# Splitting the completion semaphores of the expert weights' low parts between the Pool and Vector engines, with the waits that read them, and tidying Pool's closing gathers

A Trainium2 kernel in raw Bass, reviewed for correctness before it was run.

## The reference

~~~python
import numpy as np
import jax
import jax.numpy as jnp
def _softmax(x, axis=-1):
    return jax.nn.softmax(x, axis=axis)
def _gelu(x):
    return jax.nn.gelu(x, approximate=True)
def _silu(x):
    return jax.nn.silu(x)
def _sigmoid(x):
    return jax.nn.sigmoid(x)
def _layernorm(x, axis=-1, eps=1e-05):
    m = jnp.mean(x, axis=axis, keepdims=True)
    v = jnp.var(x, axis=axis, keepdims=True)
    return (x - m) / jnp.sqrt(v + eps)
def _scatter_add(tgt, idx, src, axis=0):
    return tgt.at[idx].add(src)
def _segment_sum(src, seg, n):
    return jax.ops.segment_sum(src, seg, n)
kernel_name = 'mk_adj_ffn_d1_adj_r2_e4a65a'
def setup_inputs(seed: int=0):
    np.random.seed(seed)
    _w = jnp.asarray
    def _rec_inputs():
        import jax
        import jax.numpy as jnp
        _gk = jax.random.key(seed)
        x = -0.0005207 + 1.001 * jax.random.normal(jax.random.fold_in(_gk, 1), (4096, 128), jnp.float32)
        _w = (1.0 + jnp.arange(4096, dtype=jnp.float32)) ** (-0.5)
        _w = _w / _w.mean()
        _pij = jnp.clip(0.00195312 * _w[:, None] * _w[None, :], 0.0, 1.0)
        _a = jax.random.uniform(jax.random.fold_in(_gk, 2), (4096, 4096)) < _pij
        _a = jnp.logical_or(_a, jnp.eye(4096, dtype=bool))
        _af = _a.astype(jnp.float32)
        _af = _af * jax.random.uniform(jax.random.fold_in(_gk, 3), (4096, 4096), jnp.float32, 0.05, 1)
        adj = _af
        return (x, adj)
    x, adj = _rec_inputs()
    def _L0_gnn_setup():
        import jax, jax.numpy as jnp
        import numpy as np
        N = 4096
        D = 128
        L = 3
        def _cxin_conv(x, a, eps, W, b):
            ax = a @ x
            h = ax + (1.0 + eps[0]) * ax
            for i in range(L):
                h = jax.nn.relu(h @ W[i].T + b[i])
            return h
        key = jax.random.key(seed)
        ks = jax.random.split(key, 8)
        s = 1.0 / np.sqrt(D)
        return {'x1': jax.random.normal(ks[0], (N, D), jnp.float32), 'x2': jax.random.normal(ks[1], (N, D), jnp.float32), 'G1': jax.random.uniform(ks[2], (N, N), jnp.float32), 'G2': jax.random.uniform(ks[3], (N, N), jnp.float32), 'eps1': jnp.zeros((1,), jnp.float32), 'eps2': jnp.zeros((1,), jnp.float32), 'W1': jax.random.normal(ks[4], (L, D, D), jnp.float32) * s, 'b1': jnp.zeros((L, D), jnp.float32), 'W2': jax.random.normal(ks[5], (L, D, D), jnp.float32) * s, 'b2': jnp.zeros((L, D), jnp.float32), 'Wm': jax.random.normal(ks[6], (D, 2 * D), jnp.float32) * (1.0 / np.sqrt(2 * D)), 'bm': jnp.zeros((D,), jnp.float32)}
    _L0_gnn_all = _L0_gnn_setup()
    _L0_gnn_in = {k: v for k, v in _L0_gnn_all.items() if k in ('x2', 'eps1', 'eps2', 'W1', 'b1', 'W2', 'b2', 'Wm', 'bm')}
    del _L0_gnn_all
    def _L0_ffn_setup():
        import jax, jax.numpy as jnp
        import numpy as np
        B, S, D, H, E, K = (8, 4096, 128, 512, 8, 2)
        key = jax.random.key(seed)
        ks = jax.random.split(key, 7)
        s_in = 1.0 / np.sqrt(D)
        s_hid = 1.0 / np.sqrt(H)
        return {'x': jax.random.normal(ks[0], (B, S, D), dtype=jnp.float32), 'Wg': jax.random.uniform(ks[1], (E, D), jnp.float32, -s_in, s_in), 'bg': jax.random.uniform(ks[2], (E,), jnp.float32, -s_in, s_in), 'W1': jax.random.uniform(ks[3], (E, H, D), jnp.float32, -s_in, s_in), 'b1': jax.random.uniform(ks[4], (E, H), jnp.float32, -s_in, s_in), 'W2': jax.random.uniform(ks[5], (E, D, H), jnp.float32, -s_hid, s_hid), 'b2': jax.random.uniform(ks[6], (E, D), jnp.float32, -s_hid, s_hid)}
    _L0_ffn_all = _L0_ffn_setup()
    _L0_ffn_in = {k: v for k, v in _L0_ffn_all.items() if k in ('Wg', 'bg', 'W1', 'b1', 'W2', 'b2')}
    del _L0_ffn_all
    return {'x': x, 'adj': adj, 'L0_gnn_x2': _L0_gnn_in['x2'], 'L0_gnn_eps1': _L0_gnn_in['eps1'], 'L0_gnn_eps2': _L0_gnn_in['eps2'], 'L0_gnn_W1': _L0_gnn_in['W1'], 'L0_gnn_b1': _L0_gnn_in['b1'], 'L0_gnn_W2': _L0_gnn_in['W2'], 'L0_gnn_b2': _L0_gnn_in['b2'], 'L0_gnn_Wm': _L0_gnn_in['Wm'], 'L0_gnn_bm': _L0_gnn_in['bm'], 'L0_ffn_Wg': _L0_ffn_in['Wg'], 'L0_ffn_bg': _L0_ffn_in['bg'], 'L0_ffn_W1': _L0_ffn_in['W1'], 'L0_ffn_b1': _L0_ffn_in['b1'], 'L0_ffn_W2': _L0_ffn_in['W2'], 'L0_ffn_b2': _L0_ffn_in['b2']}
def reference(x, adj, L0_gnn_x2, L0_gnn_eps1, L0_gnn_eps2, L0_gnn_W1, L0_gnn_b1, L0_gnn_W2, L0_gnn_b2, L0_gnn_Wm, L0_gnn_bm, L0_ffn_Wg, L0_ffn_bg, L0_ffn_W1, L0_ffn_b1, L0_ffn_W2, L0_ffn_b2):
    import jax
    import jax.numpy as jnp
    def _L0_gnn_ref(x1, x2, G1, G2, eps1, eps2, W1, b1, W2, b2, Wm, bm):
        import jax, jax.numpy as jnp
        import numpy as np
        N = 4096
        D = 128
        L = 3
        def _cxin_conv(x, a, eps, W, b):
            ax = a @ x
            h = ax + (1.0 + eps[0]) * ax
            for i in range(L):
                h = jax.nn.relu(h @ W[i].T + b[i])
            return h
        out1 = _cxin_conv(x1, G1, eps1, W1, b1)
        out2 = _cxin_conv(x2, G2, eps2, W2, b2)
        merged = jnp.concatenate((out1, out2), axis=1)
        return merged @ Wm.T + bm
    def _L0_ffn_ref(x, Wg, bg, W1, b1, W2, b2):
        import jax, jax.numpy as jnp
        import numpy as np
        B, S, D, H, E, K = (8, 4096, 128, 512, 8, 2)
        gate_scores = jnp.einsum('bsd,ed->bse', x, Wg) + bg
        topk_scores, topk_idx = jax.lax.top_k(gate_scores, K)
        topk_probs = jax.nn.softmax(topk_scores, axis=-1)
        combine = jnp.sum(topk_probs[..., None] * jax.nn.one_hot(topk_idx, E, dtype=x.dtype), axis=-2)
        out = jnp.zeros_like(x)
        for e in range(E):
            h = jax.nn.relu(jnp.einsum('bsd,hd->bsh', x, W1[e]) + b1[e])
            y = jnp.einsum('bsh,dh->bsd', h, W2[e]) + b2[e]
            out = out + combine[..., e:e + 1] * y
        return out
    x = x + _L0_gnn_ref(_layernorm(x, axis=-1), L0_gnn_x2, adj, adj, L0_gnn_eps1, L0_gnn_eps2, L0_gnn_W1, L0_gnn_b1, L0_gnn_W2, L0_gnn_b2, L0_gnn_Wm, L0_gnn_bm)
    x = x + _L0_ffn_ref(_layernorm(x, axis=-1)[None], L0_ffn_Wg, L0_ffn_bg, L0_ffn_W1, L0_ffn_b1, L0_ffn_W2, L0_ffn_b2)[0]
    return x
_drawn_inputs = setup_inputs
def setup_inputs(seed=0):
    import zlib
    import numpy as np
    out = dict(_drawn_inputs(seed))
    spreads = {'L0_gnn_b1': (0.0, 0.1), 'L0_gnn_b2': (0.0, 0.1), 'L0_gnn_bm': (0.0, 0.1)}
    factors = {'L0_ffn_b1': 6.278, 'L0_ffn_b2': 5.111}
    for name, (base, spread) in spreads.items():
        noise = np.random.default_rng([zlib.crc32(name.encode()), seed]).standard_normal(out[name].shape)
        drawn = base * np.exp(spread * noise) if base else spread * noise
        out[name] = jnp.asarray(drawn.astype(out[name].dtype))
    for name, factor in factors.items():
        out[name] = (out[name] * factor).astype(out[name].dtype)
    return out
~~~

## The kernel before

This version failed with a semaphore race:

~~~text
SemaphoreRace: DVE (I-10056) increments semaphore 175:t_wuplo from 24 to 25 and is not ordered after PE (I-5608)'s wait for it >= 24, which can be met by Pool (I-2294) (incremented it to 24) and also by this update: on hardware the wait may pass after either.
~~~

Parts that the change does not touch are left out, as marked.

~~~python
from contextlib import ExitStack
import concourse.bass as bass
from concourse import mybir
P = 128
N = 4096
D = 128
NB = 512
BLOCKS = N // NB
KT = N // P
JT = NB // P
E = 8
TOP = 2
HID = 512
HC = HID // P
LAYERS = 3
EPS = 1e-5
KC = 2
NC = KT // KC
RAW = 4
RING = 4
AHEAD = 3
TS = 256
TA = TS // P
GROUP_BLOCKS = (6, 2)
CAP = tuple(n * NB for n in GROUP_BLOCKS)
STRIDE = tuple(c + TS for c in CAP)
TILES = tuple((TOP * c // TS + E - 1 + 1) // 2 * 2 for c in CAP)
FIRST_TILE = (0, TILES[0])
ALL_TILES = sum(TILES)
WR = 4
WS = 2 * HID
BS = 8
# ... lines 33 to 36 left out
ALU = mybir.AluOpType
ACT = mybir.ActivationFunctionType
AX = mybir.AxisListType
C_EPS, C_CONV_B, C_BM, C_BG = 0, 2, 8, 9
C_ALL = 10
CHAIN = {0: ["h0"], 2: ["layer1"], 5: ["layer2"], 8: ["layer3"], 11: ["merge"], 13: ["rows"], 14: ["norm_a"],
         15: ["norm_b"], 17: ["normT"], 19: ["gates"], 21: ["top_a"], 22: ["top_b"], 24: ["rank"], 26: ["close"]}
LAST_CHAIN = {0: ["h0"], 1: ["layer1"], 2: ["layer2"], 3: ["layer3"], 4: ["merge"], 5: ["rows"], 6: ["norm_a", "norm_b"],
              7: ["normT"], 8: ["gates"], 9: ["top_a"], 10: ["top_b"], 11: ["rank"], 12: ["close"]}
IN_BODY_7 = 12
FIRST_STEP = 7
SPLIT_W = 12
POOL_TILES = IN_BODY_7 + 12
def plan(b):
# ... lines 51 to 53 left out
    for t in range(KT):
        split = [t + AHEAD] if t + AHEAD < KT or b < BLOCKS - 1 else []
        stages = [x for x in CHAIN.get(t, []) if b > 0 and (x != "close" or b == GROUP_BLOCKS[0])]
        before, after = ((t + u - FIRST_STEP) * IN_BODY_7 // (KT - FIRST_STEP) for u in range(2))
        turns.append((t, split, stages, before if b == BLOCKS - 1 and before >= 0 and after > before else None))
    return turns
def gnn_mixture(nc, adj, x, x2, wsm, wraw, wg, small, out, keepd, xs, ys):
    with ExitStack() as ctx:
        def sb(name, shape, dt=F32):
            return ctx.enter_context(nc.sbuf_tensor(name, shape, dt))
        def sem(name):
            return ctx.enter_context(nc.semaphore(name))
# ... lines 66 to 74 left out
        KEEP = NB + 2 * TOP * JT
# ... lines 76 to 79 left out
        wbuf = sb("wbuf", [P, WR, WS + BS])
        wsplit = [sb(f"wsplit{m}", [P, 2, 2, HID], F32R) for m in range(2)]
        xr = sb("xr", [P, WR, TS])
        tTh = sb("tTh", [P, 2, TS], F32R)
# ... lines 84 to 107 left out
        topi = sb("topi", [P, JT, 8], U32)
        topf = sb("topf", [P, JT, TOP])
        prob = sb("prob", [P, 3, JT])
        chose = sb("chose", [P, TOP, JT * E])
        chosen = sb("chosen", [P, (JT + 1) * E])
        bases = [sb(f"base{g}", [P, E]) for g in range(2)]
        nextslot = sb("nextslot", [P, E])
        place = sb("place", [P, JT, E])
        picked = sb("picked", [P, TOP, JT * E])
        slots = sb("slots", [P, TOP * JT], U32)
        MT = CAP[0] // TS
        steps_of = sb("steps_of", [P, E, MT])
        upto = sb("upto", [P, E, E])
        count = sb("count", [P, 4, E])
        wide8 = sb("wide8", [P, E, E])
        wideM = sb("wideM", [P, E, MT])
        tilei = sb("tilei", [1, TILES[0]])
        passed = sb("passed", [1, 2, TILES[0] * E])
        tt = sb("tt", [1, 7, TILES[0]])
        tab = [sb(f"tab{g}", [1, 2, TILES[g]], I32) for g in range(2)]
        ends_at = [sb(f"ends_at{g}", [1, E], I32) for g in range(2)]
        moved = [sb(f"moved{g}", [P, E]) for g in range(2)]
        beyond = sb("beyond", [P, 2, GROUP_BLOCKS[0] * TOP * JT * E])
        rowf = sb("rowf", [P, GROUP_BLOCKS[0], TOP * JT])
        resrow = sb("resrow", [P, BLOCKS, TOP * JT], U32)
        with nc.sbuf_tensor("Xh", [P, KT, 2 * D], F32R) as Xh, nc.sbuf_tensor("Xl", [P, KT, 2 * D], F32R) as Xl:
            pass
        gathered = sb("gathered", [P, BLOCKS, TOP * JT, D])
        kept = sb("kept", [P, BLOCKS, KEEP])
        acc = [ctx.enter_context(nc.psum_tensor(f"acc{i}", [P, NB], F32)) for i in range(2)]
        lay = [ctx.enter_context(nc.psum_tensor(f"lay{i}", [P, NB], F32)) for i in range(2)]
        upP = [ctx.enter_context(nc.psum_tensor(f"up{i}", [P, NB], F32)) for i in range(2)]
        tin = ctx.enter_context(nc.psum_tensor("tin", [P, NB], F32))
        ty = ctx.enter_context(nc.psum_tensor("ty", [P, NB], F32))
        def f(ap):
            return ap.bitcast(F32)
        def rows(ap):
            return ap.rearrange("p (j d) -> p j d", j=JT)
        def by_expert(ap):
            return ap.rearrange("p (j e) -> p j e", e=E)
        keep_p = keep[:, NB:NB + TOP * JT].rearrange("p (i j) -> p i j", i=TOP)
        keep_slot = keep[:, NB + TOP * JT:KEEP]
        sums = [upP, acc]
        small_in = sem("small_in")
        x_in = [sem(f"x_in{i}") for i in range(2)]
        x2_in = [sem(f"x2_in{i}") for i in range(2)]
        raw_in = [sem(f"raw_in{i}") for i in range(RAW)]
        xres_in, w_in, zero_out, keep_out = sem("xres_in"), sem("w_in"), sem("zero_out"), sem("keep_out")
        ends_known = sem("ends_known")
        const_step, consts, small_split = sem("const_step"), sem("consts"), sem("small_split")
        x_hi, x_lo, x2_lo, w_hi, w_lo = sem("x_hi"), sem("x_lo"), sem("x2_lo"), sem("w_hi"), sem("w_lo")
        adj_hi, adj_lo, gnn_done, acc_done = sem("adj_hi"), sem("adj_lo"), sem("gnn_done"), sem("acc_done")
        h_hi, h_split, lay_done = sem("h_hi"), sem("h_split"), sem("lay_done")
        merge_psum, merge_sb, merge_rows = sem("merge_psum"), sem("merge_sb"), sem("merge_rows")
        xn_done, ln_step, sd_done = sem("xn_done"), sem("ln_step"), sem("sd_done")
        ln_rstd, ln_done = sem("ln_rstd"), sem("ln_done")
        lnT_psum, xT_hi, xT_lo = sem("lnT_psum"), sem("xT_hi"), sem("xT_lo")
        gates_psum, gates_sb, gates_rows = sem("gates_psum"), sem("gates_sb"), sem("gates_rows")
        top_step, diff_done, exp_done = sem("top_step"), sem("diff_done"), sem("exp_done")
        chosen_done, ranks, rank_step, slots_done = sem("chosen_done"), sem("ranks"), sem("rank_step"), sem("slots_done")
        scatters, scattered, table_step, tables = sem("scatters"), sem("scattered"), sem("table_step"), sem("tables")
        rows_in = [sem(f"rows_in{i}") for i in range(WR)]
        weights_in = [sem(f"weights_in{i}") for i in range(WR)]
        t_turned, t_xhi, t_xlo, t_up, t_relu = sem("t_turned"), sem("t_xhi"), sem("t_xlo"), sem("t_up"), sem("t_relu")
        t_hi, t_lo, t_down, t_y, t_rows = sem("t_hi"), sem("t_lo"), sem("t_down"), sem("t_y"), sem("t_rows")
        t_out = sem("t_out")
        t_whi, t_wlo = ([sem(f"t_w{m}{part}") for m in ("up", "down")] for part in ("hi", "lo"))
        t_stored = [sem(f"t_stored{i}") for i in range(2)]
        kept_in = [sem(f"kept_in{i}") for i in range(2)]
        gather_in = [sem(f"gather_in{i}") for i in range(BLOCKS)]
        sum_step, summed = sem("sum_step"), sem("summed")
        locate_step, located = sem("locate_step"), sem("located")
        out_dma = sem("out_dma")
        LN_STEPS, TOP_STEPS, RANK_STEPS = 8, 5, 3
        def wait(eng, s, value):
            if not isinstance(value, int) or value > 0:
                eng.wait_ge(s, value)
        def at_block(t, j):
            return t[j] if isinstance(j, int) else t[bass.ds(j, 1)].rearrange("o p n -> (o p) n")
        def bodies(eng, body):
            body(0, 0, plan(0))
            body(1, 1, plan(1))
            with eng.Fori(1, GROUP_BLOCKS[0] // 2) as k:
                for par in range(2):
                    body(2 * k + par, par, plan(2))
            for b in range(GROUP_BLOCKS[0], BLOCKS + 1):
                body(b, b % 2, plan(b))
        def tile_turn(i, returned, turned, main, former):
            def has(k):
                return not isinstance(i, int) or 0 <= i + k < ALL_TILES
            if has(-2):
                returned(i - 2)
            if has(1):
                turned(i + 1)
            if has(0):
                main(i)
            if has(-1):
                former(i - 1)
        def weights_low(eng, m, i, slot):
            eng.wait_ge(t_whi[m], i + 1)
            eng.tensor_tensor(wsplit[m][:, slot % 2, 1, :], wbuf[:, slot, m * HID:(m + 1) * HID],
                              f(wsplit[m][:, slot % 2, 0, :]), ALU.subtract).then_inc(t_wlo[m], 1)
        def of_ring(i, slot):
            return i // WR + 1 if isinstance(i, int) else (i - slot) // WR + 1
        def by_pool(i):
            return isinstance(i, int) and i < POOL_TILES
        def group(i):
            return 0 if isinstance(i, int) and i < FIRST_TILE[1] else 1
        def last_tiles(eng, turn):
            lo, hi = FIRST_TILE[1], ALL_TILES
            for i in range(lo, lo + 2):
                turn(i, i % WR)
            with eng.Fori(0, (hi - lo) // WR - 1) as k:
                for u in range(WR):
                    turn(WR * k + (lo + 2 + u), (lo + 2 + u) % WR)
            for i in range(hi - 2, hi + 2):
                turn(i, i % WR)
        block = ctx.enter_context(nc.Block())
        @block.sync
        def _(sp):
            def load_x(q):
                if q >= 2:
                    sp.wait_ge(x_lo, q - 1)
                    sp.wait_ge(x2_lo, q - 1)
                sp.dma_start(th[:, q % 2, :], x[q]).then_inc(x_in[q % 2], 16)
                sp.dma_start(rawx2[:, q % 2, :], x2[q]).then_inc(x2_in[q % 2], 16)
            def load_adj(b, c):
                wait(sp, adj_lo, KT * b + KC * (c - RAW) + KC)
                sp.dma_start(raw[:, c % RAW, :], adj[b, c] if isinstance(b, int) else
                             adj[bass.ds(b, 1), c].rearrange("o p n -> (o p) n")).then_inc(raw_in[c % RAW], 16)
            def tile_rows(base):
                return base.rearrange("(p a) d -> p (a d)", a=TA)
            def load_rows(i, slot, g):
                at = sp.value_load(tab[g][0:1, 0, i_of(i, g)], min_val=0, max_val=E * STRIDE[g] - TS)
                wait(sp, t_turned, i - WR + 1)
                sp.dma_start(xr[:, slot, :], tile_rows(xs[g][bass.ds(at, TS), :])).then_inc(rows_in[slot], 16)
            def load_weights(i, slot, g):
                e = sp.value_load(tab[g][0:1, 1, i_of(i, g)], min_val=0, max_val=E - 1)
                wait(sp, t_y, i - WR + 1)
                sp.dma_start(wbuf[:, slot, :], wraw[bass.ds(e, 1)].rearrange("o p n -> (o p) n"))\
                    .then_inc(weights_in[slot], 16)
            def i_of(i, g):
                return slice(i - FIRST_TILE[g], i - FIRST_TILE[g] + 1) if isinstance(i, int) \
                    else bass.ds(i - FIRST_TILE[g], 1)
            def store_rows(i, slot, g):
                sp.wait_ge(t_out, i + 1)
                k = i - FIRST_TILE[g]
                dst = ys[g][k * TS:k * TS + TS, :] if isinstance(i, int) else ys[g][bass.ds(k * TS, TS), :]
                sp.dma_start(tile_rows(dst), tyr[:, slot % 2, :]).then_inc(t_stored[slot % 2], 16)
            def group_ready(g):
                sp.wait_ge(tables, g + 1)
                sp.wait_ge(scattered, 16 * TOP * JT * (GROUP_BLOCKS[0] if g == 0 else BLOCKS))
                sp.wait_ge(zero_out, 16 * E * (g + 1))
            def tiles(i, slot):
                if not isinstance(i, int) or i + 2 < ALL_TILES:
                    if isinstance(i, int) and i + 2 == FIRST_TILE[1]:
                        group_ready(1)
                    load_rows(i + 2, (slot + 2) % WR, group(i + 2))
                    load_weights(i + 2, (slot + 2) % WR, group(i + 2))
                if not isinstance(i, int) or i >= 2:
                    store_rows(i - 2, (slot - 2) % WR, group(i - 2))
            load_x(0)
            for c in range(2):
                load_adj(0, c)
            sp.dma_start(smallS[:, :], small).then_inc(small_in, 16)
            sp.dma_start(wgS[:, :], wg).then_inc(small_in, 16)
            load_x(1)
            sp.dma_start(stage_w[:, :], wsm).then_inc(w_in, 16)
# ... lines 276 to 309 left out
        def _(pool):
# ... lines 311 to 333 left out
            def x2_low(q):
                pool.wait_ge(x_hi, 2 * q + 1)
                nc.gpsimd.tensor_tensor(Xl[:, JT * q:JT * q + JT, D:2 * D], rows(rawx2[:, q % 2, :]),
                                        f(Xh[:, JT * q:JT * q + JT, D:2 * D]), ALU.subtract).then_inc(x2_lo, 1)
            def x_low(q):
                pool.wait_ge(x_hi, 2 * q + 2)
                nc.gpsimd.tensor_tensor(Xl[:, JT * q:JT * q + JT, 0:D], rows(th[:, q % 2, :]),
                                        f(Xh[:, JT * q:JT * q + JT, 0:D]), ALU.subtract).then_inc(x_lo, 1)
            def scatter(j, g, pieces=range(TOP * JT)):
                if 0 in pieces:
                    pool.wait_ge(slots_done, j + 1)
                    pool.sem_inc(scatters, 1)
                for p in pieces:
                    at = p % JT * D
                    pool.indirect_dma_start(
                        out=xs[g][:, :], in_=lnr[:, at:at + D], in_offset=None,
                        out_offset=bass.IndirectOffsetOnAxis(ap=slots[:, p:p + 1], axis=0)).then_inc(scattered, 16)
            def fill_behind(g):
                pool.wait_ge(ends_known, g + 1)
                for e in range(E):
                    at = pool.value_load(ends_at[g][0:1, e:e + 1], min_val=0, max_val=E * STRIDE[g] - TS)
                    pool.dma_start(xs[g][bass.ds(at, TS), :].rearrange("(p a) d -> p a d", a=TA),
                                 zero[:, :].rearrange("p (o d) -> p o d", o=1).to_broadcast([P, TA, D]))\
                        .then_inc(zero_out, 16)
            def load_kept(j):
                pool.wait_ge(keep_out, 16 * (j + 1))
                pool.dma_start(kept[:, j, :], keepd[j]).then_inc(kept_in[0 if j < GROUP_BLOCKS[0] else 1], 16)
            def gather(g):
                for k in range(2):
                    pool.wait_ge(t_stored[k], 16 * (FIRST_TILE[g] + TILES[g]) // 2)
                pool.wait_ge(located, g + 1)
                first = g * GROUP_BLOCKS[0]
                for j in range(first, first + GROUP_BLOCKS[g]):
                    for i in range(TOP * JT):
                        pool.indirect_dma_start(
                            out=gathered[:, j, i, :], out_offset=None, in_=ys[g][:, :],
                            in_offset=bass.IndirectOffsetOnAxis(ap=resrow[:, j, i:i + 1], axis=0)
                        ).then_inc(gather_in[j], 16)
            def weights(i):
                if by_pool(i + 1):
                    weights_low(pool, 0, i + 1, (i + 1) % WR)
                if by_pool(i):
                    weights_low(pool, 1, i, i % WR)
            x2_low(0)
            for q in range(1, BLOCKS):
                x2_low(q)
                x_low(q)
                if q == SPLIT_W // 4 + 1:
                    pool.wait_ge(w_hi, 1)
                    nc.gpsimd.tensor_tensor(Wsl[:, :], stage_w[:, :], f(Wsh[:, :]), ALU.subtract).then_inc(w_lo, 1)
            scatter(0, 0)
            with pool.Fori(1, GROUP_BLOCKS[0] - 1) as j:
                scatter(j, 0)
            scatter(GROUP_BLOCKS[0] - 1, 0)
            fill_behind(0)
            for b in range(BLOCKS - 1, BLOCKS + 1):
                pieces = []
                for t, (_, _, stages, tile) in enumerate(plan(b)):
                    if tile == 0:
                        weights_low(pool, 0, 0, 0)
                    if tile is not None:
                        weights(tile)
                    if b == BLOCKS and t == 0:
                        pool.wait_ge(gnn_done, KT * BLOCKS)
                    if b == BLOCKS and t < GROUP_BLOCKS[0]:
                        load_kept(t)
                    if "rank" in stages:
                        pieces = list(range(TOP * JT))
                    n = 1 if b < BLOCKS else TOP * JT
                    if pieces:
                        scatter(b - 1, 1, pieces[0:n])
                    pieces = pieces[n:]
            fill_behind(1)
            for j in range(GROUP_BLOCKS[0], BLOCKS):
                load_kept(j)
            for g in range(2):
                gather(g)
            for g in range(2):
                gather(g)
        @block.tensor
        def _(pe):
            def three(ps, wh, wl, ih, il, start, stop):
                pe.matmul(ps, wh, ih, start=start, stop=False)
                pe.matmul(ps, wh, il, start=False, stop=False)
                return pe.matmul(ps, wl, ih, start=False, stop=stop)
            def gnn(b, par, s):
                if isinstance(b, int) and b == 0 and s % 4 == 0:
                    pe.wait_ge(x_lo, s // 4 + 1)
                    pe.wait_ge(x2_lo, s // 4 + 1)
                pe.wait_ge(adj_lo, KT * b + s + 1)
                for half in range(2):
                    if s == 0 and not (isinstance(b, int) and b < 2):
                        pe.wait_ge(h_split, 8 * (b - 2) + half + 1)
                    at = slice(half * D, half * D + D)
                    last = three(sums[par][half][:, :], Xh[:, s, at], Xl[:, s, at], Ah[:, s % RING, :],
                                 Al[:, s % RING, :], s == 0, s == KT - 1)
                    if s == KT - 1 and half == 0:
                        last.then_inc(acc_done, 1)
                last.then_inc(gnn_done, 1)
            def turn_rows(dst, src):
                for t in range(JT):
                    at = slice(t * P, t * P + P)
                    last = pe.transpose(dst[:, at], src[:, at], ident[:, :])
                return last
            def stage(name, j):
                if name.startswith("layer"):
                    l = int(name[5:])
                    for half in range(2):
                        pe.wait_ge(h_split, 8 * j + 2 * (l - 1) + half + 1)
                        at = slice((half * LAYERS + l - 1) * D, (half * LAYERS + l) * D)
                        three(lay[half][:, :], Wsh[:, at], Wsl[:, at], lh[:, half, :], ll[:, half, :], True, True)\
                            .then_inc(lay_done, 1)
                elif name == "merge":
                    for half in range(2):
                        pe.wait_ge(h_split, 8 * j + 6 + half + 1)
                        at = slice((2 * LAYERS + half) * D, (2 * LAYERS + half + 1) * D)
                        last = three(lay[0][:, :], Wsh[:, at], Wsl[:, at], lh[:, half, :], ll[:, half, :],
                                     half == 0, half == 1)
                    last.then_inc(merge_psum, 1)
                elif name == "rows":
                    pe.wait_ge(merge_sb, j + 1)
                    turn_rows(lay[1], hbuf[:, 0, :]).then_inc(merge_rows, 1)
                elif name == "normT":
                    pe.wait_ge(ln_done, BLOCKS + j + 1)
                    turn_rows(lay[0], lnr).then_inc(lnT_psum, 1)
                elif name == "gates":
                    pe.wait_ge(xT_lo, j + 1)
                    three(lay[1][0:E, :], wgh[:, :], wgl[:, :], xTh[:, :], xTl[:, :], True, True)\
                        .then_inc(gates_psum, 1)
                elif name == "top_a":
                    pe.wait_ge(gates_sb, j + 1)
                    for t in range(JT):
                        last = pe.matmul(lay[0][:, t * E:t * E + E], hbuf[0:E, 1, t * P:t * P + P],
                                         ident[0:E, 0:E], start=True, stop=True)
                    last.then_inc(gates_rows, 1)
                elif name == "rank":
                    pe.wait_ge(chosen_done, j + 1)
                    pe.matmul(lay[1][:, 0:(JT + 1) * E], earlier[:, :], chosen[:, :], start=True, stop=False)
                    for t in range(JT):
                        m = JT - t
                        src = chosen[:, t * E:t * E + E].rearrange("p (o e) -> p o e", o=1).to_broadcast([P, m, E])
                        last = pe.matmul(lay[1][:, (t + 1) * E:(JT + 1) * E].rearrange("p (o e) -> p o e", e=E),
                                         ones[:, :], src, start=False, stop=(t == JT - 1))
                    last.then_inc(ranks, 1)
            def turn_tile(i, slot):
                pe.wait_ge(rows_in[slot], 16 * of_ring(i, slot))
                wait(pe, t_xlo, i)
                for a in range(TA):
                    at = slice(a * P, a * P + P)
                    last = pe.transpose(tin[:, at], xr[:, slot, at], ident[:, :])
                last.then_inc(t_turned, 1)
            def up_tile(i, slot):
                pe.wait_ge(t_wlo[0], i + 1)
                pe.wait_ge(t_xlo, i + 1)
                for pair in range(2):
                    wait(pe, t_relu, 2 * i - 1 + pair)
                    for half in range(2):
                        c = 2 * pair + half
                        last = three(upP[pair][:, half * TS:half * TS + TS],
                                     wsplit[0][:, slot % 2, 0, c * P:c * P + P],
                                     wsplit[0][:, slot % 2, 1, c * P:c * P + P],
                                     tTh[:, slot % 2, :], tTl[:, slot % 2, :], True, True)
                    last.then_inc(t_up, 1)
            def down_tile(i, slot):
                pe.wait_ge(t_wlo[1], i + 1)
                pe.wait_ge(t_lo, 2 * i + 2)
                wait(pe, t_out, i)
                for c in range(HC):
                    hid = (slice(None), slot % 2, c // 2, slice((c % 2) * TS, (c % 2) * TS + TS))
                    last = three(ty[:, 0:TS], wsplit[1][:, slot % 2, 0, c * P:c * P + P],
                                 wsplit[1][:, slot % 2, 1, c * P:c * P + P], tHh[hid], tHl[hid],
                                 c == 0, c == HC - 1)
                last.then_inc(t_down, 1)
            def return_tile(i, slot):
                pe.wait_ge(t_y, i + 1)
                for a in range(TA):
                    last = pe.transpose(ty[:, TS + a * P:TS + a * P + P], tyT[:, slot % 2, a * P:a * P + P], ident[:, :])
                last.then_inc(t_rows, 1)
            def tiles(i, slot):
                tile_turn(i, lambda k: return_tile(k, (slot - 2) % WR), lambda k: turn_tile(k, (slot + 1) % WR),
                          lambda k: up_tile(k, slot), lambda k: down_tile(k, (slot - 1) % WR))
            def body(b, par, turns):
                if isinstance(b, int) and b == 1:
                    pe.wait_ge(w_lo, 1)
                    pe.wait_ge(small_split, 3)
                for g, _, stages, tile in turns:
                    for name in stages:
                        if name not in ("h0", "norm_a", "norm_b", "top_b", "close"):
                            stage(name, b - 1)
                    if tile == 0:
                        turn_tile(0, 0)
                    if g is not None:
                        gnn(b, par, g)
                    if tile is not None:
                        tiles(tile, tile % WR)
            pe.wait_ge(consts, 9)
            bodies(pe, body)
            last_tiles(pe, tiles)
        @block.scalar
        def _(act):
            def high(dst, src):
                return nc.scalar.activation(dst, src, ACT.Copy)
            def adj_high(b, k):
                c, slot = k // KC, (k // KC) % RAW
                act.wait_ge(raw_in[slot], 16 * (NC // RAW * b + c // RAW + 1))
                wait(act, gnn_done, KT * b + k - RING + 1)
                high(Ah[:, k % RING, :], raw[:, slot, (k % KC) * NB:(k % KC + 1) * NB]).then_inc(adj_hi, 1)
            def x_high(q, part):
                at = slice(JT * q, JT * q + JT)
                if part == 0:
                    act.wait_ge(x2_in[q % 2], 16 * (q // 2 + 1))
                    high(Xh[:, at, D:2 * D], rows(rawx2[:, q % 2, :])).then_inc(x_hi, 1)
                    act.wait_ge(ln_step, LN_STEPS * q + 4)
                    act.activation(nrm[:, 1, :], nrm[:, 0, :], ACT.Sqrt).then_inc(sd_done, 1)
                elif part == 1:
                    act.wait_ge(ln_done, q + 1)
                    high(Xh[:, at, 0:D], rows(th[:, q % 2, :])).then_inc(x_hi, 1)
            def weights_high(m, i, slot):
                act.wait_ge(weights_in[slot], 16 * of_ring(i, slot))
                if m == 0:
                    wait(act, t_up, 2 * (i - 1))
                else:
                    wait(act, t_down, i - 1)
                high(wsplit[m][:, slot % 2, 0, :], wbuf[:, slot, m * HID:(m + 1) * HID]).then_inc(t_whi[m], 1)
            def stage(name, j, par):
                if name == "h0":
                    wait(act, merge_psum, j)
                    for half in range(2):
                        if half == 0:
                            act.wait_ge(acc_done, j + 1)
                        else:
                            act.wait_ge(gnn_done, KT * j + KT)
                        nc.scalar.activation(lh[:, half, :], sums[par][half][:, :], ACT.Copy,
# ... lines 567 to 633 left out
            for k in range(AHEAD - 1):
                adj_high(0, k)
            for part in range(2):
                x_high(0, part)
            adj_high(0, AHEAD - 1)
            act.wait_ge(small_in, 32)
# ... lines 640 to 643 left out
        def _(dve):
            def low(dst, src, hi):
                return nc.vector.tensor_tensor(dst, src, f(hi), ALU.subtract)
            def adj_low(b, k):
                dve.wait_ge(adj_hi, KT * b + k + 1)
                low(Al[:, k % RING, :], raw[:, (k // KC) % RAW, (k % KC) * NB:(k % KC + 1) * NB],
                    Ah[:, k % RING, :]).then_inc(adj_lo, 1)
            def variance(use, src):
# ... lines 652 to 656 left out
                nc.vector.tensor_tensor(mom[:, 0, :], stats[:, :, 1], stats[:, :, 4], ALU.add)
                nc.vector.tensor_tensor(mom[:, 1, :], stats[:, :, 1], stats[:, :, 4], ALU.subtract)
                nc.vector.tensor_tensor(mom[:, 2, :], stats[:, :, 2], stats[:, :, 5], ALU.add).then_inc(ln_step, 1)
                dve.wait_ge(ln_step, base + 2)
# ... lines 661 to 667 left out
            def normalise(use, dst, src):
# ... lines 669 to 680 left out
                for t in range(JT):
                    at = slice(t * D, t * D + D)
                    last = nc.vector.tensor_scalar(dst[:, at], src[:, at], mean[:, t:t + 1], nrm[:, 5, t:t + 1],
                                                   ALU.subtract, ALU.mult)
                last.then_inc(ln_done, 1)
            def x_prepare(q, part):
                at = slice(JT * q, JT * q + JT)
                if part == 0:
                    dve.wait_ge(x_in[q % 2], 16 * (q // 2 + 1))
                    variance(q, th[:, q % 2, :])
                elif part == 1:
                    normalise(q, th[:, q % 2, :], th[:, q % 2, :])
                else:
                    dve.wait_ge(x_hi, 2 * q + 2)
                    low(Xl[:, at, 0:D], rows(th[:, q % 2, :]), Xh[:, at, 0:D]).then_inc(x_lo, 1)
            def stage(name, j, par):
                if name == "h0":
                    for half in range(2):
                        dve.wait_ge(h_hi, 8 * j + half + 1)
                        nc.vector.scalar_tensor_tensor(out=ll[:, half, :], in0=sums[par][half][:, :],
                                                       scalar=eps1p[:, half:half + 1], in1=f(lh[:, half, :]),
                                                       op0=ALU.mult, op1=ALU.subtract).then_inc(h_split, 1)
                elif name.startswith("layer"):
                    l = int(name[5:])
# ... lines 705 to 721 left out
                elif name == "top_a":
# ... lines 723 to 729 left out
                    dve.wait_ge(top_step, base + 1)
                    nc.vector.tensor_tensor(prob[:, 0, :], top[:, :, 1], top[:, :, 0], ALU.subtract)\
                        .then_inc(diff_done, 1)
                    for t in range(JT):
# ... lines 734 to 768 left out
                elif name == "close":
                    close(0 if j < GROUP_BLOCKS[0] else 1)
            table_steps = [0]
            def close(g):
# ... lines 773 to 783 left out
                nc.vector.tensor_copy(ends_at[g][:, :], nextslot[0:1, :]).then_inc(ends_known, 1)
                then(nc.vector.tensor_tensor(tokens, nextslot[:, :], bases[g][:, :], ALU.subtract))
                if g == 0:
                    nc.vector.tensor_copy(nextslot[:, :], bases[1][:, :])
# ... lines 788 to 791 left out
                then(nc.vector.tensor_reduce(ends, wide8[:, :, :], AX.X, ALU.add))
                nc.vector.tensor_tensor(tokens, ends, tiles_of, ALU.subtract)
                then(nc.vector.tensor_tensor(ge, tilei[:, 0:n].rearrange("p (i o) -> p i o", o=1)
                                             .to_broadcast([1, n, E]), wide(ends[0:1], [1, n, E]), ALU.is_ge))
                nc.vector.scalar_tensor_tensor(out=shifts, in0=tokens, scalar=float(TS), in1=bases[g][:, :],
                                               op0=ALU.mult, op1=ALU.subtract)
                then(nc.vector.tensor_tensor(ge_tiles, ge, wide(tiles_of[0:1], [1, n, E]), ALU.mult))
                nc.vector.tensor_copy(moved[g][:, 0:1], shifts[:, 0:1])
                nc.vector.tensor_tensor(moved[g][:, 1:E], shifts[:, 1:E], shifts[:, 0:E - 1], ALU.subtract)
                nc.vector.tensor_reduce(each(0), ge, AX.X, ALU.add)
                then(nc.vector.tensor_reduce(each(1), ge_tiles, AX.X, ALU.add))
                nc.vector.tensor_scalar(each(2), each(0), float(E), None, ALU.is_lt)
                nc.vector.tensor_scalar(each(4), each(0), float(STRIDE[g]), None, ALU.mult)
                then(nc.vector.tensor_tensor(each(3), tilei[:, 0:n], each(1), ALU.subtract))
                then(nc.vector.tensor_scalar(each(5), each(3), float(TS), None, ALU.mult))
                then(nc.vector.tensor_tensor(each(6), each(4), each(5), ALU.add))
                nc.vector.tensor_tensor(tab[g][:, 0, :], each(6), each(2), ALU.mult)
                nc.vector.tensor_tensor(tab[g][:, 1, :], each(0), each(2), ALU.mult).then_inc(tables, 1)
            def turned_tile(i, slot):
                dve.wait_ge(t_xhi, i + 1)
                low(tTl[:, slot % 2, :], tin[:, 0:TS], tTh[:, slot % 2, :]).then_inc(t_xlo, 1)
                if not by_pool(i):
                    weights_low(dve, 0, i, slot)
            def split_tile(i, slot):
                for pair in range(2):
# ... lines 817 to 820 left out
                    low(tHl[:, slot % 2, pair, :], th[:, pair, :], tHh[:, slot % 2, pair, :]).then_inc(t_lo, 1)
                if not by_pool(i):
                    weights_low(dve, 1, i, slot)
            def return_tile(i, slot):
# ... lines 825 to 883 left out
            for k in range(AHEAD - 1):
                adj_low(0, k)
            for part in range(3):
                x_prepare(0, part)
            adj_low(0, AHEAD - 1)
            dve.wait_ge(small_in, 32)
# ... lines 890 to 900 left out
def kernel(x, adj, L0_gnn_x2, L0_gnn_eps1, L0_gnn_eps2, L0_gnn_W1, L0_gnn_b1, L0_gnn_W2, L0_gnn_b2, L0_gnn_Wm,
# ... lines 902 to 930 left out
    args = [nc.dram_tensor(n, a.shape, F32, kind="ExternalInput").ap() for n, a in arrays.items()]
    out = nc.dram_tensor("out_rows", (BLOCKS, P, NB), F32, kind="ExternalOutput").ap()
    keepd = nc.dram_tensor("keepd", (BLOCKS, P, NB + 2 * TOP * JT), F32, kind="Internal").ap()
    xs = [nc.dram_tensor(f"slots{g}", (E * STRIDE[g], D), F32, kind="Internal").ap() for g in range(2)]
    ys = [nc.dram_tensor(f"results{g}", (TS * TILES[g], D), F32, kind="Internal").ap() for g in range(2)]
# ... lines 936 to 940 left out
~~~

## The change

The low halves of the expert weights are computed by Pool for the first `POOL_TILES` tiles and by the Vector engine for the rest. Each engine now counts on its own semaphore, `t_wlo_pool[m]` or `t_wlo_dve[m]`. `wait_weights` makes the TensorEngine wait on the one that belongs to the tile, with the Vector count starting at zero at tile 24. Pool's tail now gathers each group's result rows once.

~~~diff
--- before.py
+++ after.py
@@ -170,9 +170,10 @@
         weights_in = [sem(f"weights_in{i}") for i in range(WR)]
         t_turned, t_xhi, t_xlo, t_up, t_relu = sem("t_turned"), sem("t_xhi"), sem("t_xlo"), sem("t_up"), sem("t_relu")
         t_hi, t_lo, t_down, t_y, t_rows = sem("t_hi"), sem("t_lo"), sem("t_down"), sem("t_y"), sem("t_rows")
         t_out = sem("t_out")
-        t_whi, t_wlo = ([sem(f"t_w{m}{part}") for m in ("up", "down")] for part in ("hi", "lo"))
+        t_whi, t_wlo_pool, t_wlo_dve = ([sem(f"t_w{m}{part}") for m in ("up", "down")]
+                                        for part in ("hi", "lo_pool", "lo_dve"))
         t_stored = [sem(f"t_stored{i}") for i in range(2)]
         kept_in = [sem(f"kept_in{i}") for i in range(2)]
         gather_in = [sem(f"gather_in{i}") for i in range(BLOCKS)]
         sum_step, summed = sem("sum_step"), sem("summed")
@@ -205,9 +206,15 @@
                 former(i - 1)
         def weights_low(eng, m, i, slot):
             eng.wait_ge(t_whi[m], i + 1)
             eng.tensor_tensor(wsplit[m][:, slot % 2, 1, :], wbuf[:, slot, m * HID:(m + 1) * HID],
-                              f(wsplit[m][:, slot % 2, 0, :]), ALU.subtract).then_inc(t_wlo[m], 1)
+                              f(wsplit[m][:, slot % 2, 0, :]), ALU.subtract)\
+                .then_inc(t_wlo_pool[m] if by_pool(i) else t_wlo_dve[m], 1)
+        def wait_weights(eng, m, i):
+            if by_pool(i):
+                eng.wait_ge(t_wlo_pool[m], i + 1)
+            else:
+                eng.wait_ge(t_wlo_dve[m], i + 1 - POOL_TILES)
         def of_ring(i, slot):
             return i // WR + 1 if isinstance(i, int) else (i - slot) // WR + 1
         def by_pool(i):
             return isinstance(i, int) and i < POOL_TILES
@@ -407,10 +414,8 @@
             for j in range(GROUP_BLOCKS[0], BLOCKS):
                 load_kept(j)
             for g in range(2):
                 gather(g)
-            for g in range(2):
-                gather(g)
         @block.tensor
         def _(pe):
             def three(ps, wh, wl, ih, il, start, stop):
                 pe.matmul(ps, wh, ih, start=start, stop=False)
@@ -482,9 +487,9 @@
                     at = slice(a * P, a * P + P)
                     last = pe.transpose(tin[:, at], xr[:, slot, at], ident[:, :])
                 last.then_inc(t_turned, 1)
             def up_tile(i, slot):
-                pe.wait_ge(t_wlo[0], i + 1)
+                wait_weights(pe, 0, i)
                 pe.wait_ge(t_xlo, i + 1)
                 for pair in range(2):
                     wait(pe, t_relu, 2 * i - 1 + pair)
                     for half in range(2):
@@ -494,9 +499,9 @@
                                      wsplit[0][:, slot % 2, 1, c * P:c * P + P],
                                      tTh[:, slot % 2, :], tTl[:, slot % 2, :], True, True)
                     last.then_inc(t_up, 1)
             def down_tile(i, slot):
-                pe.wait_ge(t_wlo[1], i + 1)
+                wait_weights(pe, 1, i)
                 pe.wait_ge(t_lo, 2 * i + 2)
                 wait(pe, t_out, i)
                 for c in range(HC):
                     hid = (slice(None), slot % 2, c // 2, slice((c % 2) * TS, (c % 2) * TS + TS))
~~~

## The check

The check is the build for the chip, then a run in the instruction-level simulator with its race detector on. The run must end, and the outputs must be finite and agree with the reference within bounds. The ways it can end:

A. it passes
B. a data race: two accesses to the same memory (SBUF, PSUM or DRAM) that nothing orders, a PSUM bank conflict among them
C. a semaphore race: a wait that different increments can meet, or an increment or clear that is not ordered with a wait and can change what the wait sees
D. deadlock or hang: instructions wait on each other for ever, whether the build finds the cycle, the simulator stops, or the run times out
E. NaN or inf turns up in an output or on the way
F. wrong values: finite, but they differ from the reference by more than the check allows
G. a read of memory that was never written or still holds another tile's data, or an access out of bounds
H. the build refuses the kernel: no space, an operand or instruction that the hardware rules do not allow, or a check of the builder such as low-precision accumulation
I. the chip stops the program with an error

## The review, before the run

**Sizes.** `TILES` is (32, 16), so `ALL_TILES` is 48, and `POOL_TILES` is 24. Body 7 runs tiles 0 to 11. Body 8 starts at tile 12, and `last_tiles` takes 32 to 47: integers 32 and 33, a loop over 34 to 45, then 46 and 47, plus two drain turns.

**`t_wlo_pool[m]`.** Only Pool increments it. For m=0, `weights_low(pool, 0, 0, 0)` covers tile 0 and `weights(i)` covers i+1 while `by_pool(i + 1)`, giving tiles 0 to 23 in order. For m=1, `by_pool(i)` gives 0 to 23. Both end at 24. PE waits for `i + 1`, at most 24. No second engine can meet the wait.

**`t_wlo_dve[m]`.** Only DVE increments it, under `if not by_pool(i)`. Tile 24 brings it to 1 and tile 47 to 24. PE waits for `i + 1 - POOL_TILES`, which is 1 at tile 24 and 24 at tile 47. In the loop, `i` is an expression, so `by_pool` is false on both sides and the wait value is an expression. `wait(sp, t_turned, i - WR + 1)` already uses the same arithmetic.

**The reported race.** DVE's tile 24 increment now lands on a semaphore that PE's tile 23 wait does not read. Within each new semaphore, one engine increments in program order.

**Buffers across the handover.** Tile 24 reuses the `wsplit` slot of tile 22, which Pool wrote.
- DVE waits `t_whi[0] >= 25`.
- ACT raised that after `wait(act, t_up, 2 * (i - 1))`, that is 46, so `up_tile(22)` has finished.
- `up_tile(22)` had waited for Pool's count of 23.
- For m=1 the same chain goes through `t_down`.

**`wbuf` reuse.** The load of tile i waits `t_y >= i - WR + 1`. That follows `down_tile(i - 4)`, which now waits on the right engine's semaphore. Safe.

**Deadlock.** At turn i, DVE's `turned_tile(i + 1)` needs ACT's high part, which needs `up_tile(i - 1)` from the previous turn. `split_tile(i)` needs `t_down >= i - 1`, which is PE's turn i-1. No wait points forward. After tile 23 Pool has only block 7's scatter, `fill_behind(1)`, the last `load_kept` calls and the gathers. SP's `group_ready(1)` at tile 30 needs 1024 on `scattered` and 256 on `zero_out`, and none of the Pool work behind them waits for a tile past 24.

**Gathers.** Each block gets 8 indirect DMAs, so `gather_in[j]` ends at 128 instead of 256. The removed second pass rewrote `gathered` with nothing ordering it against the sums. The first pass waits `t_stored[k]` at 256 and then 384, which is 16 and then 24 stores per parity. Group 1's stores go to `ys[1]`, so they do not touch what `gather(0)` reads. `kept` and `gathered` lie over the freed `Xh` and `Xl`, and `pool.wait_ge(gnn_done, KT * BLOCKS)` still precedes both.

**Build.** Counting `sem(...)` calls puts the old `t_wlo[0]` at index 75, which agrees with the reported number 175. The list now ends near 195, below the 256 the Trainium skill's overview gives. `by_pool` is defined after its new users in the same closure, but it is called only later. The generator yields three lists for three names. A leftover `t_wlo` in an unshown line would be a name error, but no shown user remains.

**Numerics and layouts.** The subtraction, its operands and the matmuls are unchanged.

**Least trust.** The reported failure came at DVE's tile 24 split. Nothing later was confirmed by that run: tiles 24 to 47, `close(1)`, the register-indexed loop, and the sums, which are mostly not shown. The sums should wait for 128 on `gather_in[j]`; a wait for 256 would now hang. A second mixed-engine semaphore in that tail is the other open risk.

Chances: A 79%, B 4%, C 5%, D 4%, E 1%, F 3%, G 1%, H 2%, I 1%.

Forecast: A

## The result

The version passed the check.

## Why

**What the earlier run decides.** The race named `t_wuplo`, which is `t_wlo[0]`. The DVE update from 24 to 25 was not ordered after PE's wait for 24. Pool counts tiles 0 to 23, so that update is DVE's tile 24 and the wait is `up_tile(23)`.

Nothing ordered the two. In `tile_turn`, PE runs `turned(i + 1)` before `main(i)`, so tile 24 is turned ahead of `up_tile(23)`. DVE's other gate, `t_whi[0] >= 25`, rests on ACT's `wait(act, t_up, 2 * (i - 1))`, which is 46 and proves only `up_tile(22)`. With Pool still at 23, a DVE increment could have made 24 and let PE read tile 23's low half before Pool wrote it.

**The new counts.** Incrementer and waiter choose the semaphore by the same `by_pool(i)`.
- Pool's side: 24 increments for each `m`, from tiles 0 to 23. PE waits for `i + 1`, at most 24.
- DVE's side: tiles 24 to 33 give 10, tiles 34 to 45 give 12, tiles 46 and 47 give 2, so 24. PE waits for `i + 1 - POOL_TILES`, 1 to 24.

Each semaphore has one incrementing engine in its own order, so one set of increments can meet a wait. Inside `Fori` the index is not an integer, so `by_pool` is false; that is right here because the loop begins at turn 34, past `POOL_TILES`.

**The `m` = 1 half.** It was exposed in the same way: `up_tile(24)` precedes `down_tile(23)` in PE's turn, and ACT's `wait(act, t_down, i - 1)` is 23, which proves `down_tile(22)`. The tool message names `t_wlo[0]` alone, so this one was not reported. The change splits both.

**Buffers at the handover.** Separate semaphores do not free the order of the memory. DVE's tile 24 overwrites the `wsplit` slot of tile 22. The chain is Pool's count 23, `up_tile(22)`, `t_up`, ACT, `t_whi[0]`, DVE. For `wbuf`, `wait(sp, t_y, i - WR + 1)` places the load after `down_tile(i - 4)`, which waited for the `m` = 1 low half and follows `up_tile(i - 4)`, which waited for the other.

**Gathers.** Each block now gets 8 DMAs, so `gather_in[j]` ends at 128. The lines that wait on it are left out and unchanged. Since the run ended, no such wait needs more than 128. A second pass would have written `gathered` again with no wait that the first pass had not already met.

**Slips that would break it (not run).**
- `eng.wait_ge(t_wlo_dve[m], i + 1)` would ask tile 47 for 48 when only 24 increments come. PE would already stop at tile 24, which would need 25 increments: DVE's later ones depend on that tile.
- `i - POOL_TILES` would make tile 24 wait for 0 and read a low half that nothing orders.
- Choosing by `by_pool` in `weights_low` alone would leave PE's waits on a count that stops at 24.

**Not settled.** The split and the removed gathers came in one version, so no run shows whether the split alone would pass. The second pass's fault, if it was one, was never reported.

## On a chip

A simulator pass covers one modelled timing and the orders the race detector knows. The Trainium skill's DMA page says that a DMA's sixteen increments land separately and that two DMAs in flight on one semaphore can fill each other's count. `gather(0)` waits for 256 on `t_stored[k]`, to which group 1's stores also add, so on a chip it depends on the guard that keeps a later store of that parity from starting early, and any such guard is in lines left out.

## The review in hindsight

The forecast was right. The deciding step was the pair of counts: "No second engine can meet the wait" for Pool's semaphore, and 1 at tile 24 to 24 at tile 47 for DVE's, with the loop's non-integer index checked against `by_pool`. It then traced the `wsplit` handover through `t_whi` and `t_up` instead of assuming that two semaphores were enough.

There are two small gaps. It says that DVE's increment "now lands on a semaphore that PE's tile 23 wait does not read" without showing why the old order was open; PE's turn order, `turned(i + 1)` before `main(i)`, is the reason.

On the gathers it says that group 1's stores "do not touch what `gather(0)` reads". That closes the memory but not the count: those stores raise the same `t_stored[k]` that `gather(0)` waits on. The check passed, and the lines that would guard it are left out, so the gap did not affect the outcome.

## What to carry to other kernels

When work passes from one engine to another partway through a sequence, and the newcomer's increments are not ordered after the old engine's or after the wait, give each engine its own completion semaphore; a shared count can then let the newcomer's first increment stand in for the old engine's last. Choose the semaphore by one predicate on both sides and subtract the handover index from the second wait. Then prove the buffer reuse across the handover separately, through the reader's completion, because the semaphore split does not supply that order.
